# A change to a kernel

A Trainium2 kernel in raw Bass. Each change is traced through the code before it is run; then its result is given, and at the end why.

## The inputs

From the reference program:

~~~python
kernel_name = 'mk_adaln_d4_jaxref_r8_7a2975'
~~~

The reference program's inputs, by name, type and shape:

~~~text
L0_attn_x: float32 [8, 256, 128]
L0_attn_W_qkv: float32 [128, 384]
L0_attn_b_qkv: float32 [384]
L0_attn_W_out: float32 [128, 128]
L0_attn_b_out: float32 [128]
L0_ffn_norm1_w: float32 [128]
L0_ffn_norm2_w: float32 [128]
L0_ffn_Wq: float32 [128, 128]
L0_ffn_Wdkv: float32 [64, 128]
L0_ffn_Wuk: float32 [128, 64]
L0_ffn_Wuv: float32 [128, 64]
L0_ffn_Wo: float32 [128, 128]
L0_ffn_ln_g: float32 [64]
L0_ffn_ln_b: float32 [64]
L0_ffn_gate_w: float32 [4, 128]
L0_ffn_gate_b: float32 [4]
L0_ffn_W1: float32 [4, 512, 128]
L0_ffn_b1: float32 [4, 512]
L0_ffn_W2: float32 [4, 128, 512]
L0_ffn_b2: float32 [4, 128]
L0_c: float32 [8, 128]
L0_wmod: float32 [128, 768]
L1_attn_Wq: float32 [128, 128]
L1_attn_bq: float32 [128]
L1_attn_Wk: float32 [128, 128]
L1_attn_bk: float32 [128]
L1_attn_Wv: float32 [128, 128]
L1_attn_bv: float32 [128]
L1_attn_Wo: float32 [128, 128]
L1_attn_bo: float32 [128]
L1_attn_entropy_ema: float32 [16]
L1_attn_entropy_threshold: float32 [16]
L1_ffn_router_w: float32 [32, 128]
L1_ffn_router_bias: float32 [32]
L1_ffn_gate_w: float32 [32, 128, 128]
L1_ffn_up_w: float32 [32, 128, 128]
L1_ffn_down_w: float32 [32, 128, 128]
L1_ffn_sgate_w: float32 [512, 128]
L1_ffn_sup_w: float32 [512, 128]
L1_ffn_sdown_w: float32 [128, 512]
L1_c: float32 [8, 128]
L1_wmod: float32 [128, 768]
L2_attn_wq: float32 [128, 128]
L2_attn_bq: float32 [128]
L2_attn_wk: float32 [128, 128]
L2_attn_bk: float32 [128]
L2_attn_wv: float32 [128, 128]
L2_attn_bv: float32 [128]
L2_attn_wo: float32 [128, 128]
L2_attn_bo: float32 [128]
L2_ffn_proj: float32 [128, 16]
L2_ffn_C1: float32 [16, 64]
L2_ffn_Win1: float32 [129, 64]
L2_ffn_Wout1: float32 [512, 64]
L2_ffn_C2: float32 [16, 64]
L2_ffn_Win2: float32 [513, 64]
L2_ffn_Wout2: float32 [128, 64]
L2_c: float32 [8, 128]
L2_wmod: float32 [128, 768]
L3_attn_ln_gamma: float32 [128]
L3_attn_ln_beta: float32 [128]
L3_attn_w_qkv: float32 [128, 3072]
L3_attn_w_out: float32 [1024, 128]
L3_ffn_gate_w: float32 [1, 128, 8]
L3_ffn_experts: float32 [8, 128, 128]
L3_c: float32 [8, 128]
L3_wmod: float32 [128, 768]
~~~

## The kernel

This version passes the check below. Parts that the changes do not touch are left out, as marked.

~~~python
import numpy as np
from contextlib import ExitStack
import concourse.bass as bass
from concourse import mybir
F32 = mybir.dt.float32
BF16 = mybir.dt.bfloat16
I32 = mybir.dt.int32
ALU = mybir.AluOpType
ACT = mybir.ActivationFunctionType
AX = mybir.AxisListType
P = 128
B, S, D = 8, 256, 128
T = S // P
H = 16
HD = D // H
HPG = 2
NG = H // HPG
PARTS = 3
# ... lines 19 to 24 left out
E0, C0 = 4, 4
E1, TOP1, SH1 = 32, 4, 4
EA = E1 + SH1
DOWN_AT = 3 * D + 2 * E1 + 2 * EA * P
E2, R2, O2 = 16, 64, 4
E3 = 8
M3 = S // E3
ROUNDS3 = 8
# ... lines 33 to 49 left out
PHASES = ["l0_attn", "l0_ffn", "l1_attn", "l1_ffn", "l2_attn", "l2_ffn", "l3_attn", "l3_ffn", "l3_out"]
WEIGHED = PHASES[:-1]
PAIRS = B // 2
PASSES = {**dict.fromkeys(PHASES, B), "l1_ffn": PAIRS, "l2_ffn": PAIRS, "l3_ffn": 1, "l3_out": PAIRS}
# ... lines 54 to 78 left out
class Signal:
    def __init__(self, sem, per, passes=PASSES, before=0):
        self.sem, self.per = sem, per
        self.base = {}
        total = before
        for ph in PHASES:
            self.base[ph] = total
# ... lines 86 to 92 stand in the diff
RUNS = {"l0_attn": (0, 2 * B), "l2_attn": (2 * B, B)}
MODS = {"l0_attn": 0, "l1_attn": 6, "l2_attn": 8}
# ... lines 95 to 101 left out
GROUP = H // 2
PV_COLS = 32
COL_GROUPS = P // PV_COLS
PV_STEP = COL_GROUPS * PV_COLS + HD + 1
ROUNDS = GROUP // COL_GROUPS
# ... lines 107 to 119 left out
    def __init__(self, sem, per, first=0):
        self.sem, self.per, self.first = sem, per, first
    def __call__(self, m, n):
        return (m - self.first) * self.per + n
def adaln_program(nc, x_in, c_in, const_in, ali_in, weights_in, out):
    ctx = ExitStack()
    with ctx:
        def sb(name, shape, dt=F32):
            return ctx.enter_context(nc.sbuf_tensor(name, shape, dt))
        def signal(name, **per):
            return Signal(ctx.enter_context(nc.semaphore(name)), per)
        def wide_signal(name, **per):
            return Signal(ctx.enter_context(nc.semaphore(name)), per, ONCE)
# ... lines 133 to 139 left out
        def C(name, rows=P):
            at, n = consts_at[name]
            return const[0:rows, at:at + n]
        places = {ph: offsets(COLUMNS[ph]) for ph in WEIGHED}
        region = [sb(f"weights{i}", [P, max(places[ph][1] for ph in WEIGHED[i::2])]) for i in range(2)]
        def W(ph, name, rows=P):
            at, n = places[ph][0][name]
            return region[WEIGHED.index(ph) % 2][0:rows, at:at + n]
        silu_c = sb("silu_c", [P, 4 * B])
        silu_b = sb("silu_b", [P, P])
        ones = sb("ones", [P, P])
        identb = sb("identb", [P, P], BF16)
# ... lines 152 to 168 left out
        gap = sb("gap", [P, 1])
# ... lines 170 to 178 left out
        kT = sb("kT", [P, NG3, S])
# ... lines 180 to 187 left out
        O = sb("O", [P, T, H * HD3])
        big = sb("big", [P, ROWS1, S])
        small = [sb(f"small{i}", [P, T * E1]) for i in range(10)]
# ... lines 191 to 216 left out
        masks3 = sb("masks3", [P, T, B, E3])
        gates_all = V[:, 0, :].rearrange("p (b d) -> p b d", b=B)
        N16 = B * T
        def rows(first, n):
            return big[:, first:first + n, :].rearrange("p r k -> p (r k)")
        feats = big[:, 0:B, :]
        normed = rows(8, 8).rearrange("p (j d) -> p j d", d=D)
        silu_8 = rows(16, 4).rearrange("p (b n) -> p b n", b=B)
# ... lines 225 to 229 left out
        one, total = rows(29, 1)[:, 0:N16], rows(29, 1)[:, N16:2 * N16]
        top8 = rows(29, 1)[:, 128:256].rearrange("p (j e) -> p j e", e=8)
        weights_all = rows(30, 2).rearrange("p (j e) -> p j e", e=E1)
        ranks_gate, ranks_z = big[:, 20:28, :], big[0:R2, 8:16, :]
        pair_feat = O[:, 0, 0:2 * S]
        pair_sum = O[:, 1, 0:2 * S].rearrange("p (j d) -> p j d", d=D)
        pair_weight = O[:, 0, 512:640].rearrange("p (j e) -> p j e", e=E1)
        pair_rank2 = O[R2:2 * R2, 0, 512:1024]
        colmax = sb("colmax", [P, T * B * E3])
# ... lines 239 to 244 stand in the diff
        staging = rows(16, 16)
        v_room = [staging[:, 1224 * i:1224 * (i + 1)] for i in range(3)] + [kT[:].rearrange("p g n -> p (g n)")[:, 0:1224]]
# ... lines 247 to 311 left out
        heads = dict.fromkeys(attn, H)
# ... lines 313 to 316 left out
        x_loaded, c_loaded, const_loaded, silu_done, masks_ready, stored = map(
            once, ("x_loaded", "c_loaded", "const_loaded", "silu_done", "masks_ready", "stored"))
        fixed_ready = once("fixed_ready")
        loaded = [once(f"weights_loaded_{ph}") for ph in WEIGHED]
# ... lines 321 to 328 stand in the diff
        wide_ready = wide_signal("wide_ready", **dict.fromkeys(wide, PAIRS))
        wide_turned = wide_signal("wide_turned", **dict.fromkeys(wide, PAIRS))
# ... lines 331 to 337 stand in the diff
        proj_psum = signal("proj_psum", **n_proj)
        qkv_ready = signal("qkv_ready", **n_qkv)
# ... lines 340 to 343 left out
        max_ready = signal("max_ready", **heads)
        probs_ready = signal("probs_ready", **heads)
# ... lines 346 to 352 stand in the diff
            tally(n, 1) for n in ("norm_var", "norm_rstd", "normed_ready", "norm_turned", "norm_feat"))
        qk_psum, qk_taken, value_psum, value_taken, parts_split = (
# ... lines 355 to 381 left out
        front_rstd = signal("front_rstd", **n_front_norm)
        front_ready = signal("front_ready", **n_front_turn)
# ... lines 384 to 392 stand in the diff
        keep_exp, keep_exped, keep_count = once("keep_exp"), once("keep_exped"), once("keep_count")
        down_loaded, sign_done = once("down_loaded"), once("sign_done")
        keys_taken, guess_ready = (signal(n, l1_attn=1) for n in ("keys_taken", "guess_ready"))
        guess_psum = signal("guess_psum", l1_attn=4)
# ... lines 397 to 403 stand in the diff
        bisect_step = signal("bisect_step", l1_attn=SEARCH_STEPS * BISECT_RAISES)
# ... lines 405 to 411 left out
        z_psum = Signal(ctx.enter_context(nc.semaphore("z_psum")), {"l2_ffn": 1}, before=PAIRS)
        z_ready = signal("z_ready", l2_ffn=1)
# ... lines 414 to 419 stand in the diff
        scaled = signal("scaled", l3_attn=H)
# ... lines 421 to 424 left out
        def both(row):
            return row.unsqueeze(1).to_broadcast([P, T, row.shape[1]])
# ... lines 427 to 444 left out
        def expand_half(queue, m, u):
            for i in range(HPG):
                for slot, of in enumerate(SLOTS):
                    to = slice(64 * i + HD * slot, 64 * i + HD * slot + HD)
                    at = slice((2 * i + u) * HD * HALF, (2 * i + u + 1) * HD * HALF)
                    queue.dma_start(stacks[m % STACKS][to, u * HALF:(u + 1) * HALF], pair_of(m, at, *of)).then_inc(stack_in[u].sem, 16)
# ... lines 451 to 477 left out
        def _(sp):
# ... lines 479 to 483 left out
            sp.dma_start(silu_c[:], c_in).then_inc(c_loaded, 16)
            sp.dma_start(const[:], const_in).then_inc(const_loaded, 16)
            sp.wait_ge(masks_ready, 6)
            sp.dma_start(future[64:P, :], future[0:64, :]).then_inc(masks_ready, 16)
            sp.dma_start(future_t[0:64, :], future_t[64:P, :]).then_inc(masks_ready, 16)
            sp.wait_ge(stacks_clear, 1)
            stage = staging.rearrange("p (g side n) -> p g side n", side=2, n=S)
            for i in range(HPG):
                at = 64 * i + STACK_ROWS
                sp.dma_start(stage[at:at + ALI_ROWS], ali_in[i].rearrange("r (g side n) -> r g side n", side=2, n=S)).then_inc(ali_loaded, 16)
            for i in range(HPG):
                sp.dma_start(stage[64 * i + MAX_ROW:64 * i + FULL_ROWS, :, 1, :], ones_f).then_inc(ali_loaded, 16)
            def expand_l1(b, ph="l1_attn"):
                sp.wait_ge(parts_ready.sem, parts_ready(ph, b, 1))
                for u in range(2):
                    if b:
                        sp.wait_ge(scores_psum.sem, scores_psum(ph, b - 1, (u + 1) * H // 2))
                    for i in range(HPG):
                        for slot, of in enumerate(SLOTS):
                            to = slice(64 * i + HD * slot, 64 * i + HD * slot + HD)
                            at = slice((2 * i + u) * HD * HALF, (2 * i + u + 1) * HD * HALF)
                            sp.dma_start(stack[to, u * HALF:(u + 1) * HALF], pair(at, *of)).then_inc(stacked[u].sem, 16)
            def expand_piped(ph):
                first, many = RUNS[ph]
                if ph == "l2_attn":
                    sp.wait_ge(stacks_clear, 8)
                    for st in stacks:
                        for i in range(HPG):
                            sp.dma_start(st[64 * i + MAX_ROW:64 * i + FULL_ROWS, :, 1, :], ones_h).then_inc(ali_loaded, 16)
                    sp.wait_ge(ali_loaded, 16 * HPG * (2 + STACKS))
                else:
                    sp.wait_ge(stacks_clear, 4)
                for m in range(first, first + many):
                    sp.wait_ge(parts_split.sem, parts_split(m, 1))
                    if B <= m < B + STACKS:
                        sp.wait_ge(turned_psum.sem, turned_psum(m - STACKS, NU))
                        for i in range(HPG):
                            at = 64 * i + STACK_ROWS
                            sp.dma_start(stacks[m % STACKS][at:at + ALI_ROWS, :, 0, :], no_bias).then_inc(bias_gone, 16)
                    for u in range(2 if m > first else 1):
                        if m > first:
                            sp.wait_ge(stack_in[u].sem, stack_in[u](m, 0))
                        if m >= first + STACKS:
                            sp.wait_ge(turned_psum.sem, turned_psum(m - STACKS, 3 * u + 3))
                        expand_half(sp, m, u)
            load(1)
            for i, ph in enumerate(WEIGHED):
                if 1 <= i < len(WEIGHED) - 1:
                    sp.wait_ge(pass_done.sem, pass_done(ph, 0, 1))
                    if ph == "l1_ffn":
                        n = places[ph][1]
                        sp.dma_start(region[i % 2][:, DOWN_AT:n], weights_in[ph][:, DOWN_AT:n]).then_inc(down_loaded, 16)
                    load(i + 1)
                if ph in RUNS:
                    expand_piped(ph)
# ... lines 539 to 547 stand in the diff
            nc.gpsimd.memset(future[:], 0.0).then_inc(masks_ready, 1)
            nc.gpsimd.memset(future_t[:], 0.0).then_inc(masks_ready, 1)
            pool.wait_ge(masks_ready, 3)
            nc.gpsimd.affine_select(out=identb[:], in_=identb[:], compare_op=ALU.not_equal, fill=1.0, base=0,
                                    pattern=[[-1, P]], channel_multiplier=1).then_inc(masks_ready, 1)
            nc.gpsimd.affine_select(out=future[:], in_=future[:], compare_op=ALU.is_ge, fill=MASKED, base=0,
                                    pattern=[[-1, P]], channel_multiplier=1).then_inc(masks_ready, 1)
            nc.gpsimd.affine_select(out=future_t[:], in_=future_t[:], compare_op=ALU.is_ge, fill=MASKED, base=0,
# ... lines 556 to 560 left out
            def l3_scale(h, ph="l3_attn"):
# ... lines 562 to 565 left out
                nc.gpsimd.tensor_tensor(row, row, rinv[:, h % H, :].unsqueeze(2).to_broadcast([P, T, S]), ALU.mult).then_inc(scaled.sem, 1)
            def l3_rope_sum(n, j, ph="l3_attn"):
# ... lines 568 to 571 left out
                to = (queries3, keys3)[j][:, n % SLOTS3, :]
                nc.gpsimd.tensor_tensor(to, turns3[j][0], turns3[j][1], ALU.add).then_inc(qkv_ready.sem, 1)
# ... lines 574 to 596 left out
            def split_max(m, u):
# ... lines 598 to 602 left out
                to = nmax_parts[u].rearrange("p (t i r a) -> p t i r a", t=T, i=HPG, r=PARTS)
# ... lines 604 to 621 left out
            def prepare_piped(ph):
                if ph == "l0_attn":
                    pool.wait_ge(stacks_clear, 4)
                for i in range(2):
                    for t in range(T):
                        link(nc.gpsimd.memset(v_padded[i][t][:, 0:H * PV_COLS], 0.0))
                        for u in range(2):
                            at = u * GROUP * PV_COLS
                            to = v_padded[i][t][:, at:at + ROUNDS * PV_STEP].rearrange("p (i c) -> p i c", i=ROUNDS)[:, :, HD:HD + COL_GROUPS * PV_COLS]
# ... lines 631 to 695 left out
            def guess(b, ph="l1_attn"):
                value, step = guesses[b % 3][:, 0, :], guesses[b % 3][:, 1, :]
# ... lines 698 to 708 left out
            def start_ends(b, ph="l1_attn"):
                at, step = b % 2, guesses[b % 3][:, 1, :]
# ... lines 711 to 781 left out
            for ph in WEIGHED:
# ... lines 783 to 795 left out
                if ph == "l3_ffn":
                    pool.wait_ge(routes_ready, 1)
                    nc.gpsimd.partition_all_reduce(colmax[:], routes[:].rearrange("p t b e -> p (t b e)"), P,
                                                   bass.bass_isa.ReduceOp.max).then_inc(sink_max, 1)
        @block.tensor
        def _(pe):
            mm = nc.tensor.matmul
# ... lines 803 to 817 stand in the diff
                        last = nc.tensor.transpose(pb[2 + u][:, i * P:(i + 1) * P], normed[:, 4 * u + i, :], C("ident"))
                    last.then_inc(wide_turned.sem, 1)
                n = W(ph, logits).shape[1]
                for u in range(PAIRS):
                    pe.wait_ge(wide_feat.sem, wide_feat(ph, 0, u + 1))
                    for j in range(4 * u, 4 * u + 4):
                        last = mm(pb[1][:, j * n:(j + 1) * n], feats[:, j // T, j % T * P:(j % T + 1) * P], W(ph, logits),
                                  start=True, stop=True)
                last.then_inc(wide_logits.sem, 1)
            def mod_piped(ph):
                pe.wait_ge(pass_done.sem, pass_done(ph, 0, 1))
                layer = PHASES.index(ph) // 2
# ... lines 830 to 839 left out
            def mod_ffn(ph="l0_ffn"):
# ... lines 841 to 848 left out
                nc.tensor.transpose(pb[7][0:64, 3 * P:4 * P], W(ph, "lnb"), C("ident")).then_inc(mod_psum, 1)
# ... lines 850 to 911 left out
            def turn_max(m, u):
# ... lines 913 to 931 left out
                rows = PARTS * GROUP
# ... lines 933 to 943 left out
                    last = nc.tensor.transpose(pb[6][:, t * P:(t + 1) * P], xb[:, t, :], C("ident"))
# ... lines 945 to 963 left out
                    last = nc.tensor.transpose(pb[6][0:64, t * P:(t + 1) * P], front_n[:, t, 0:64], C("ident"))
# ... lines 965 to 991 left out
                        last = nc.tensor.transpose(pb[7][:, at:at + P], o_rows[u][:, t * P:(t + 1) * P], C("ident"))
# ... lines 993 to 996 left out
                    last = nc.tensor.transpose(pb[7][:, t * P:(t + 1) * P], o_tokens[:, t * D:(t + 1) * D], C("ident"))
# ... lines 998 to 1008 left out
                    last = nc.tensor.transpose(pb[7][:, t * P:(t + 1) * P], nb[:, t, :], C("ident"))
# ... lines 1010 to 1102 left out
            def l1_modulation(ph="l1_attn"):
                pe.wait_ge(pass_done.sem, pass_done(ph, 0, 1))
                layer = PHASES.index(ph) // 2
# ... lines 1106 to 1120 left out
                    last = nc.tensor.transpose(pb[0][:, t * P:(t + 1) * P], xb[:, t, :], C("ident"))
# ... lines 1122 to 1135 left out
                    last = nc.tensor.transpose(pb[5][:, t * P:(t + 1) * P], compact[:, 1, t * P:(t + 1) * P], C("ident"))
# ... lines 1137 to 1179 left out
                        last = nc.tensor.transpose(pb[6 + h % 2][:, at], row_of(b, 2 * h + t)[:, k * P:(k + 1) * P], C("ident"))
                last.then_inc(probsT_psum.sem, 1)
            def l1_weigh(b, h, ph="l1_attn"):
# ... lines 1183 to 1187 left out
                wide = HD + 1
# ... lines 1189 to 1203 left out
                    last = nc.tensor.transpose(pb[5][:, t * P:(t + 1) * P], tokens1[:, t, :], C("ident"))
# ... lines 1205 to 1262 left out
            def l1_ffn(p, ph="l1_ffn"):
# ... lines 1264 to 1287 left out
                        last = nc.tensor.transpose(pb[2 + u][0:E2, i * P:(i + 1) * P], mix[:, 4 * u + i, :], C("ident"))
# ... lines 1289 to 1300 left out
            def l2_ffn(p, following, ph="l2_ffn"):
# ... lines 1302 to 1316 left out
                mm(pb[7][:, 0:3 * D], silu_b[:], W(ph, "wmod"), start=True, stop=True).then_inc(front_mod.sem, 1)
# ... lines 1318 to 1322 left out
                    last = nc.tensor.transpose(pb[7][:, t * P:(t + 1) * P], front_n[:, t, :], C("ident"))
# ... lines 1324 to 1380 left out
            def l3_project_out(b, t, ph="l3_attn"):
# ... lines 1382 to 1387 left out
                if t == T - 1:
                    last.then_inc(out_psum.sem, 1)
            def l3_attn(ph="l3_attn"):
                pe.wait_ge(pass_done.sem, pass_done(ph, 0, 0))
# ... lines 1392 to 1414 left out
            def l3_route():
                for r in range(ROUNDS3):
                    pe.wait_ge(sink_next, r + 1)
                    for t in range(T):
                        last = mm(pb[0][:, 0:B * E3], ones[:], routes[:, t].rearrange("p b e -> p (b e)"), start=t == 0, stop=t == T - 1)
                    last.then_inc(sink_sum, 1)
                pe.wait_ge(sink_next, ROUNDS3 + 1)
                for t in range(T):
                    last = nc.tensor.transpose(pb[1][0:B * E3, t * P:(t + 1) * P], routes[:, t].rearrange("p b e -> p (b e)"), C("ident"))
                last.then_inc(sink_sum, 1)
                pe.wait_ge(sink_next, ROUNDS3 + 2)
                n = B * E3
# ... lines 1427 to 1442 stand in the diff
            pe.wait_ge(loaded[0], 16)
# ... lines 1444 to 1448 left out
            wide_front("l1_ffn", "router")
# ... lines 1450 to 1458 left out
            with pe.Fori(0, PAIRS - 1) as p:
                l2_ffn(p, p + 1)
            l2_ffn(PAIRS - 1, None)
            pe.wait_ge(loaded[6], 16)
            l3_attn()
# ... lines 1464 to 1471 stand in the diff
            count = [0]
            def step(ins):
                count[0] += 1
                ins.then_inc(dve_step.sem, 1)
            def settle(ph, b):
                dve.wait_ge(dve_step.sem, dve_step(ph, b, count[0]))
            def settle_apart(ph, b):
                settle(ph, b)
# ... lines 1480 to 1489 left out
            def front_row(ph, b):
                front_count[0] = 0
                if b == 0:
                    dve.wait_ge(pass_done.sem, pass_done(ph, 0, 0))
# ... lines 1494 to 1497 left out
                layer = PHASES.index(ph) // 2
                V_.tensor_copy(silu_b[:], silu_c[:, bass.ds(b + layer * B, 1)].to_broadcast([P, P])).then_inc(front_silu.sem, 1)
# ... lines 1500 to 1511 left out
            def front_modulate(ph, b):
                dve.wait_ge(front_feat.sem, front_feat(ph, b, 1))
                shift, scale, gate = (mod3[:, j * D:(j + 1) * D] for j in range(3))
# ... lines 1515 to 1526 left out
            def wide_step_of(ins):
                wide_count[0] += 1
                ins.then_inc(wide_step, 1)
            def wide_settle():
# ... lines 1531 to 1538 stand in the diff
                wide_step_of(V_.memset(gap[:], 0.0))
                for j in range(N16):
                    wide_step_of(V_.bn_aggr(wide_moments[:, j, :], wide_stats[:, j, :]))
                wide_settle()
                V_.tensor_scalar(wide_var, wide_moments[:, :, 1], LN_EPS, None, ALU.add).then_inc(wide_var_ready.sem, 1)
# ... lines 1544 to 1549 stand in the diff
                    if j % 4 == 3:
                        last.then_inc(wide_ready.sem, 1)
            def wide_gates(ph):
                dve.wait_ge(wide_mod.sem, wide_mod(ph, 0, 2))
                half = lambda v, u: v[:, u * 4 * D:(u + 1) * 4 * D]
                for u in range(2):
                    wide_step_of(V_.tensor_scalar(half(gate_mag, u), pb[6 + u][:], -1.0, 0.25, ALU.mult, ALU.max))
                    wide_step_of(V_.tensor_scalar(half(gate_two, u), pb[6 + u][:], 0.0, 2.0, ALU.is_ge, ALU.mult))
                wide_settle()
                for u in range(2):
                    wide_step_of(V_.tensor_tensor(half(gate_mag, u), pb[6 + u][:], half(gate_mag, u), ALU.max))
                wide_settle()
                wide_step_of(V_.scalar_tensor_tensor(gates_all, gate_two.rearrange("p (b d) -> p b d", b=B), 1.0,
                                                     gate_mag.rearrange("p (b d) -> p b d", b=B), ALU.subtract, ALU.mult))
# ... lines 1564 to 1573 left out
            def take_pair(ph, p):
                V_.tensor_copy(pair_feat.rearrange("p (r k) -> p r k", r=2), big[:, bass.ds(p * 2, 2), :]).then_inc(pair_ready.sem, 1)
# ... lines 1576 to 1642 left out
                    dve.wait_ge(pass_done.sem, pass_done("l0_ffn", (m - H_RING) % B, 2))
# ... lines 1644 to 1737 left out
            def mod_piped(ph):
                layer = PHASES.index(ph) // 2
# ... lines 1740 to 1764 left out
            def max_piped(m, k):
# ... lines 1766 to 1770 left out
                to = nmax_t[:, t, h0:h0 + 1024 // n].rearrange("p (a i) -> p i a", i=HPG)
# ... lines 1772 to 1779 left out
            def values_piped(m):
# ... lines 1781 to 1786 left out
                for t in range(T):
                    for u in range(2):
                        at = u * GROUP * PV_COLS
                        to = v_padded[m % 2][t][:, at:at + ROUNDS * PV_STEP].rearrange("p (i c) -> p i c", i=ROUNDS)[:, :, 0:COL_GROUPS * PV_COLS]
                        to = to.rearrange("p i (a c) -> p i a c", a=COL_GROUPS)[:, :, :, 0:HD]
# ... lines 1792 to 1797 left out
            def tokens_piped(m):
# ... lines 1799 to 1803 left out
                for i in range(ROUNDS):
                    to = o_tokens.rearrange("p (x i a d) -> p x i a d", i=ROUNDS, a=COL_GROUPS, d=HD)[:, :, i]
# ... lines 1806 to 1884 left out
                def then(ins):
                    n[0] += 1
                    ins.then_inc(keep_count, 1)
                    dve.wait_ge(keep_count, n[0])
# ... lines 1889 to 1919 left out
                def then(ins, it):
                    raised[0] += 1
                    ins.then_inc(bisect_step.sem, 1)
                    dve.wait_ge(bisect_step.sem, bisect_step(ph, b, raised[0]) + it * BISECT_RAISES)
# ... lines 1924 to 1971 left out
            def l1_modulation(ph="l1_attn"):
                layer = PHASES.index(ph) // 2
# ... lines 1974 to 2132 left out
            def weighed(b, ph="l1_attn"):
# ... lines 2134 to 2136 left out
                wide = H * (HD + 1)
# ... lines 2138 to 2288 left out
            def take_pair_first(ph):
                dve.wait_ge(wide_feat.sem, wide_feat(ph, 0, 1))
                V_.tensor_copy(pair_feat.rearrange("p (r k) -> p r k", r=2), feats[:, 0:2, :]).then_inc(pair_ready.sem, 1)
            def l1_ffn(p, following, ph="l1_ffn"):
# ... lines 2293 to 2328 left out
            def end_pair(ph, p):
                settle(ph, p)
                step(V_.tensor_tensor(by_row(pair_sum), by_row(pair_sum), pair_gates(p), ALU.mult))
                settle(ph, p)
                V_.tensor_tensor(pair_rows(p), pair_rows(p), pair_sum, ALU.add).then_inc(pass_done.sem, 1)
                assert count[0] == DVE_STEPS[ph], f"NSTEPS main {ph} {count[0]}"
# ... lines 2335 to 2417 left out
            def l2_ffn(p, following, ph="l2_ffn"):
# ... lines 2419 to 2449 left out
            def l3_max(h, ph="l3_attn"):
# ... lines 2451 to 2453 left out
                V_.tensor_reduce(nmax[:, h % H, :], tiles(pb[h % 3][:]), AX.X, ALU.max, negate=True).then_inc(max_ready.sem, 1)
# ... lines 2455 to 2465 left out
            def l3_end(b, ph="l3_attn"):
                dve.wait_ge(out_psum.sem, out_psum(ph, b, 1))
                if b:
                    dve.wait_ge(pass_done.sem, pass_done(ph, b, 0))
                V_.tensor_copy(sum_b[:], tiles(pb[7][:, S:S + T * D])).then_inc(out_taken.sem, 1)
                dve.wait_ge(out_taken.sem, out_taken(ph, b, 1))
# ... lines 2472 to 2474 left out
                V_.tensor_tensor(row, row, sum_b[:], ALU.add).then_inc(pass_done.sem, 1)
# ... lines 2476 to 2506 left out
            def l3_ffn(ph="l3_ffn"):
                wide_front(ph)
# ... lines 2509 to 2515 stand in the diff
                n = [0]
                def then(ins):
                    n[0] += 1
                    ins.then_inc(sink_step, 1)
                    dve.wait_ge(sink_step, n[0])
                over_t = lambda v: v.unsqueeze(1).to_broadcast([P, T, B * E3])
                cols = routes[:].rearrange("p t b e -> p t (b e)")
                rows = routes[:].rearrange("p t b e -> p (t b) e")
                cs = colsum[:].rearrange("p b e -> p (b e)")
                over_e = lambda v: v.unsqueeze(2).to_broadcast([P, T * B, E3])
                dve.wait_ge(routes_ready, 1)
                dve.wait_ge(sink_max, 1)
                then(V_.tensor_tensor(cs, colmax[:, 0:B * E3], colmax[:, B * E3:], ALU.max))
# ... lines 2529 to 2534 stand in the diff
                    then(V_.tensor_reduce(rowsum3[:], rows, AX.X, ALU.add))
                    then(V_.reciprocal(best[:], rowsum3[:]))
                    V_.tensor_tensor(rows, rows, over_e(best[:]), ALU.mult).then_inc(sink_next, 1)
                R = B * E3
                gate, work, key, strict, seen, same, run, one = (qT[0:R, i, :] for i in range(8))
                top = small[9][0:R, 0:M3]
                dve.wait_ge(sink_sum, ROUNDS3 + 1)
# ... lines 2542 to 2558 left out
                then(V_.tensor_scalar(strict, strict, float(E3), -float(E3), ALU.mult, ALU.add))
                V_.scalar_tensor_tensor(key, strict, C("expert1", R), same, ALU.add, ALU.mult).then_inc(sink_next, 1)
                dve.wait_ge(sink_sum, ROUNDS3 + 2)
                keys = masks3[:].rearrange("p t b e -> p (t b) e")
                won = colmax[:].rearrange("p (r e) -> p r e", e=E3)
# ... lines 2564 to 2597 stand in the diff
            dve.wait_ge(fixed_ready, 3)
            link(V_.memset(ones_f, 1.0))
# ... lines 2600 to 2604 left out
            V_.memset(gap[:], 0.0).then_inc(pass_done.sem, 1)
# ... lines 2606 to 2618 left out
            with dve.Fori(0, PAIRS - 1) as p:
                l2_ffn(p, p + 1)
            l2_ffn(PAIRS - 1, None)
            dve.wait_ge(loaded[6], 16)
            l3_attn()
# ... lines 2624 to 2633 stand in the diff
                act.wait_ge(wide_scaled.sem, wide_scaled(ph, 0, 1))
                for u in range(PAIRS):
                    act.wait_ge(wide_turned.sem, wide_turned(ph, 0, u + 1))
                    for i in range(2):
                        b = 2 * u + i
                        last = nc.scalar.activation(feats[:, b, :], pb[2 + u][:, i * S:(i + 1) * S], ACT.Identity,
                                                    bias=shift_8[:, b:b + 1], scale=scale_8[:, b:b + 1])
# ... lines 2641 to 2663 left out
            def take_normed(m):
# ... lines 2665 to 2668 left out
                if is_ffn(m):
                    bias, scale = zero_n, norm1_n
                else:
                    bias, scale = shift_n[:, b:b + 1], scale_n[:, b:b + 1]
                nc.scalar.activation(feat_ring[:, m % FEATS, :], pb[6][:, 0:S], ACT.Identity, bias=bias, scale=scale).then_inc(norm_feat.sem, 1)
            def take_latent(m):
# ... lines 2675 to 2677 left out
                nc.scalar.activation(latent_ring[0:64, m % FEATS, :], pb[6][0:64, 0:S], ACT.Identity,
                                     bias=latent_shift, scale=latent_scale).then_inc(latent_feat.sem, 1)
            def take_post(m):
                act.wait_ge(post_turned.sem, post_turned(m, 1))
                if is_ffn(m - 1):
                    act.wait_ge(rise_psum.sem, rise_psum(m - 1, 2 * E0))
                nc.scalar.activation(next_feat[:], pb[7][:, 0:S], ACT.Identity, bias=zero_n, scale=norm2_n).then_inc(post_feat.sem, 1)
            def relu(m, e, ph="l0_ffn"):
# ... lines 2686 to 2689 left out
                for u in range(2):
                    act.wait_ge(rise_psum.sem, rise_psum(m, 2 * e + u + 1))
                    for c in range(2):
                        at = e * C0 + 2 * u + c
                        last = nc.scalar.activation(hid[:, e % 2, 2 * u + c, :], pb[2 * (e % 2) + u][:, c * S:(c + 1) * S], ACT.Relu,
                                                    bias=W(ph, "b1")[:, at:at + 1])
# ... lines 2696 to 2739 left out
            def l1_exps(b, h, ph="l1_attn"):
# ... lines 2741 to 2744 left out
                for t in range(T):
                    last = nc.scalar.activation(row_of(b, h * T + t), bank[:, t * S:(t + 1) * S], ACT.Exp,
                                                bias=nmax[:, h, t:t + 1], accum_out=sums_of(b)[:, h, t:t + 1])
# ... lines 2748 to 2839 left out
            def l1_ffn(p, ph="l1_ffn"):
# ... lines 2841 to 2854 left out
            def l2_ffn(p, ph="l2_ffn"):
                act.wait_ge(z_psum.sem, z_psum(ph, p, 0))
                for c in range(O2):
                    act.wait_ge(hid_psum.sem, hid_psum(ph, p, c + 1))
                    nc.scalar.activation(gelus(c), pb[2 + c][:], ACT.Gelu).then_inc(hid_ready.sem, 1)
# ... lines 2860 to 2865 left out
            def l3_exps(h, ph="l3_attn"):
# ... lines 2867 to 2870 left out
                for t in range(T):
                    last = nc.scalar.activation(probs3[h % SLOTS3][:, t * S:(t + 1) * S], pb[h % 3][:, t * S:(t + 1) * S], ACT.Exp,
                                                bias=nmax[:, h % H, t:t + 1], accum_out=rowsum[:, h % H, t:t + 1])
# ... lines 2874 to 2887 left out
            def l3_take_weighed(n, ph="l3_attn"):
                b, g = of3(n)
                act.wait_ge(pv_done.sem, pv_done(ph, b, g + 1))
                if g == 0 and b >= 2:
                    act.wait_ge(out_psum.sem, out_psum(ph, b - 2, 1))
                nc.scalar.activation(feats3[b % 2][:, g, :], pb[6][:, 0:S], ACT.Copy).then_inc(o_feat.sem, 1)
            def l3_attn(ph="l3_attn"):
                l3_take_modulation(0)
                l3_take_front(0)
                for n in range(0, N3 + 3):
# ... lines 2898 to 2908 left out
                        l3_exps(2 * n + 1)
                    if there(n - 1):
# ... lines 2911 to 2916 stand in the diff
            l1_attn()
            l1_front()
            with act.Fori(0, PAIRS) as p:
                l1_ffn(p)
            piped("l2_attn")
            l2_front()
            with act.Fori(0, PAIRS) as p:
# ... lines 2924 to 2929 stand in the diff
    out["first"] = np.tile(np.arange(E0, 0, -1.0), (P, 1))
    out["order8"] = np.tile(np.arange(LEFT), (P, 1))
    k = np.arange(1, E2 + 1)
    out["karange"], out["kinv"] = np.tile(k, (P, 1)), np.tile(1.0 / k, (P, 1))
    out["expert1"] = (row % E3 + 1)[:, None]
# ... lines 2935 to 3014 left out
    for i, ph in enumerate(WEIGHED):
# ... lines 3016 to 3039 left out
    for ph in WEIGHED:
# ... lines 3041 to 3047 left out
~~~

## The check

Each version is built for the chip and then run in the instruction-level simulator with its race detector on. The run must end, and the outputs must be finite and agree with the reference within bounds. A version can fail by a data race, a semaphore race, a deadlock, NaN or inf, wrong values, a read of memory that it has not written, or a refusal by the build. The simulator fills memory that was never written with NaN and refuses most reads of bytes that still belong to an earlier tile.

## Change 1, to the kernel above

~~~diff
--- before.py
+++ after.py
@@ -86,7 +86,7 @@
             total += per.get(ph, 0) * passes[ph]
     def __call__(self, ph, b, n):
         return b * self.per[ph] + (self.base[ph] + n)
-DVE_STEPS = {"l1_ffn": 4, "l2_ffn": 3, "l3_attn": 1, "l3_out": 36}
+DVE_STEPS = {"l1_ffn": 4, "l2_ffn": 3, "l3_attn": 1}
 FRONT_STEPS = {"l3_attn": 24}
 N3 = B * NG3
 PIPED = {"l0_attn": 0, "l0_ffn": B, "l2_attn": 2 * B}
@@ -239,6 +239,12 @@
         colsum = sb("colsum", [P, B, E3])
         rowsum3 = sb("rowsum3", [P, T * B])
         best = sb("best", [P, T * B])
+        gates_col, mag_col, two_col = (small[1][:, i * B:(i + 1) * B] for i in range(3))
+        no_shift, numbers = small[1][:, 24:25], small[1][:, 32:32 + E3]
+        winner = small[0][:, 0:N16 // 2].bitcast(BF16)
+        masked = [rows(8 + 2 * e, 2) for e in range(E3)]
+        gated = [kT[:, 4 + 2 * i:6 + 2 * i, :].rearrange("p g n -> p (g n)") for i in range(2)]
+        OUT_BANKS3 = (6, 7, 0, 1)
         ps = ctx.enter_context(nc.psum_tensor("bank", [P, 8, 512], F32))
         pb = [ps[:, i, :] for i in range(8)]
         stacks = [stack] + [halves(big[:, 8 * i:8 * i + 8, :]).rearrange("p (g side) n -> p g side n", side=2) for i in range(2)]
@@ -321,8 +327,8 @@
         pass_done = signal("pass_done", **every)
         wide = ("l1_ffn", "l2_ffn", "l3_ffn")
         wide_step = once("wide_step")
-        wide_silu = wide_signal("wide_silu", **dict.fromkeys(wide, 1))
-        wide_mod = wide_signal("wide_mod", **dict.fromkeys(wide, 2))
+        wide_silu = wide_signal("wide_silu", l1_ffn=1, l2_ffn=1)
+        wide_mod = wide_signal("wide_mod", l1_ffn=2, l2_ffn=2, l3_ffn=1)
         n_wide_norm = {"l1_ffn": 1, "l2_ffn": 2, "l3_ffn": 1}
         wide_var_ready = wide_signal("wide_var_ready", **n_wide_norm)
         wide_rstd_ready = wide_signal("wide_rstd_ready", **n_wide_norm)
@@ -331,7 +337,7 @@
         wide_scaled = wide_signal("wide_scaled", **dict.fromkeys(wide, 1))
         wide_feat = wide_signal("wide_feat", **dict.fromkeys(wide, PAIRS))
         wide_logits = wide_signal("wide_logits", **dict.fromkeys(wide, 1))
-        pair_ready = signal("pair_ready", l1_ffn=1, l2_ffn=1, l3_out=1)
+        pair_ready = signal("pair_ready", l1_ffn=1, l2_ffn=1)
         tok_ready = signal("tok_ready", **n_turn)
         turned = signal("turned", **n_turn)
         feat_ready = signal("feat_ready", **n_turn)
@@ -346,7 +352,7 @@
         probsT_psum = signal("probsT_psum", **heads)
         probsT_ready = signal("probsT_ready", **heads)
         pv_done = signal("pv_done", **pairs)
-        out_psum = signal("out_psum", l1_attn=1, l2_ffn=1, l3_attn=1)
+        out_psum = signal("out_psum", l1_attn=1, l2_ffn=1, l3_attn=1, l3_out=1)
         silu_spread, mod_psum, mod_taken, pad_clear, link_dve, link_pool = map(
             once, ("silu_spread", "mod_psum", "mod_taken", "pad_clear", "link_dve", "link_pool"))
         norm_var, norm_rstd, normed_ready, norm_turned, norm_feat = (
@@ -384,9 +390,9 @@
         front_turned = signal("front_turned", **n_front_turn)
         front_feat = signal("front_feat", l1_attn=1, l3_attn=2)
         hid_psum = signal("hid_psum", l1_ffn=EA, l2_ffn=O2)
-        hid_ready = signal("hid_ready", l0_ffn=E0 * 2, l1_ffn=EA, l2_ffn=O2)
+        hid_ready = signal("hid_ready", l0_ffn=E0 * 2, l1_ffn=EA, l2_ffn=O2, l3_out=E3)
         silu_g = signal("silu_g", l1_ffn=EA)
-        expert_psum = signal("expert_psum", l0_ffn=E0, l1_ffn=EA, l3_out=2)
+        expert_psum = signal("expert_psum", l0_ffn=E0, l1_ffn=EA, l3_out=E3)
         expert_used = signal("expert_used", l0_ffn=E0, l1_ffn=EA)
         relu_done = Tally(hid_ready.sem, 2 * E0, B)
         fall_psum, fall_used = (Tally(n.sem, E0, B) for n in (expert_psum, expert_used))
@@ -397,7 +403,7 @@
         guess_taken = signal("guess_taken", l1_attn=3)
         start_asked, start_ready, ends_ready, over_ready = (
             signal(n, l1_attn=1) for n in ("start_asked", "start_ready", "ends_ready", "over_ready"))
-        out_taken = signal("out_taken", l1_attn=1, l3_attn=1)
+        out_taken = signal("out_taken", l1_attn=1, l3_attn=1, l3_out=1)
         cand_ready, marked_ready = (signal(n, l1_attn=GROUPS) for n in ("cand_ready", "marked_ready"))
         mid_ready = signal("mid_ready", l1_attn=QUICK_STEPS)
         counts_act = signal("counts_act", l1_attn=QUICK_STEPS)
@@ -414,6 +420,7 @@
         rope_ready = signal("rope_ready", l3_attn=2 * NG3)
         v_psum = signal("v_psum", l3_attn=NG3)
         v_ready = signal("v_ready", l3_attn=NG3)
+        masked_ready, masked_used, gated_ready, rows_psum = hid_ready, expert_psum, out_taken, out_psum
         routes_ready = once("routes_ready")
         sink_max, sink_next, sink_sum, sink_step = map(once, ("sink_max", "sink_next", "sink_sum", "sink_step"))
         rinv_ready = signal("rinv_ready", l3_attn=NG3)
@@ -539,9 +546,10 @@
                 if ph == "l1_attn":
                     for b in range(B):
                         expand_l1(b)
-            sp.wait_ge(pass_done.sem, sum(PASSES.values()) + 1)
-            sp.dma_start(out.rearrange("b (t p) d -> p (b t) d", p=P), x[:]).then_inc(stored, 16)
-            sp.wait_ge(stored, 16)
+            for u in range(PAIRS):
+                sp.wait_ge(pass_done.sem, pass_done("l3_out", u, 2))
+                sp.dma_start(out[2 * u:2 * u + 2].rearrange("b (t p) d -> p (b t) d", p=P), x[:, 2 * T * u:2 * T * (u + 1), :]).then_inc(stored, 16)
+            sp.wait_ge(stored, 16 * PAIRS)
         @block.gpsimd
         def _(pool):
             nc.gpsimd.memset(identb[:], 0.0).then_inc(masks_ready, 1)
@@ -803,15 +811,16 @@
             def wide_front(ph, logits):
                 pe.wait_ge(pass_done.sem, pass_done(ph, 0, 1))
                 layer = PHASES.index(ph) // 2
-                for j in range(2):
+                for j in range(3 if ph == "l3_ffn" else 2):
                     last = mm(pb[0][:, j * B:(j + 1) * B], W(ph, "wmod")[:, j * D:(j + 1) * D],
                               silu_c[:, layer * B:(layer + 1) * B], start=True, stop=True)
                 last.then_inc(wide_mod.sem, 1)
-                pe.wait_ge(wide_silu.sem, wide_silu(ph, 0, 1))
-                for b in range(B):
-                    last = mm(pb[6 + b // 4][:, b % 4 * D:(b % 4 + 1) * D], silu_8[:, b, :], W(ph, "wmod")[:, 2 * D:3 * D],
-                              start=True, stop=True)
-                last.then_inc(wide_mod.sem, 1)
+                if ph != "l3_ffn":
+                    pe.wait_ge(wide_silu.sem, wide_silu(ph, 0, 1))
+                    for b in range(B):
+                        last = mm(pb[6 + b // 4][:, b % 4 * D:(b % 4 + 1) * D], silu_8[:, b, :], W(ph, "wmod")[:, 2 * D:3 * D],
+                                  start=True, stop=True)
+                    last.then_inc(wide_mod.sem, 1)
                 for u in range(PAIRS):
                     pe.wait_ge(wide_ready.sem, wide_ready(ph, 0, u + 1))
                     for i in range(4):
@@ -1427,16 +1436,30 @@
                 for t in range(T):
                     last = nc.tensor.transpose(pb[0][:, t * n:(t + 1) * n], qT[0:n, 2, t * P:(t + 1) * P], C("ident", n)[:, 0:n])
                 last.then_inc(sink_sum, 1)
-            def l3_out(p, ph="l3_out"):
-                pe.wait_ge(pair_ready.sem, pair_ready(ph, p, 1))
-                for r in range(2):
-                    if r:
-                        pe.wait_ge(pass_done.sem, pass_done(ph, p, 1))
-                    for t in range(T):
-                        for j in range(2):
-                            last = mm(pb[4 * r + 2 * t + j][:], pair_feat[:, (r * T + t) * P:(r * T + t + 1) * P],
-                                      W("l3_ffn", "experts")[:, j * 512:(j + 1) * 512], start=True, stop=True)
-                    last.then_inc(expert_psum.sem, 1)
+            def l3_products(u):
+                for e in range(E3):
+                    pe.wait_ge(masked_ready.sem, masked_ready("l3_out", u, e + 1))
+                    mm(pb[OUT_BANKS3[u]][:], W("l3_ffn", "experts")[:, e * D:(e + 1) * D], masked[e], start=e == 0,
+                       stop=e == E3 - 1).then_inc(masked_used.sem, 1)
+            def l3_back(u):
+                pe.wait_ge(gated_ready.sem, gated_ready("l3_out", u, 1))
+                for j in range(2 * T):
+                    last = nc.tensor.transpose(pb[2 + u][:, j * P:(j + 1) * P], gated[u % 2][:, j * P:(j + 1) * P], C("ident"))
+                last.then_inc(rows_psum.sem, 1)
+            def l3_out():
+                pe.wait_ge(sink_next, ROUNDS3 + 3)
+                for u in range(PAIRS):
+                    for i in range(2):
+                        for t in range(T):
+                            j = t * B + 2 * u + i
+                            last = mm(pb[2 + u][:, (i * T + t) * P:(i * T + t + 1) * P], winner[:, j:j + 1].to_broadcast([P, P]), identb[:],
+                                      start=True, stop=True)
+                    last.then_inc(sink_sum, 1)
+                l3_products(0)
+                for u in range(1, PAIRS):
+                    l3_products(u)
+                    l3_back(u - 1)
+                l3_back(PAIRS - 1)
             pe.wait_ge(masks_ready, 6 + 2 * 16)
             pe.wait_ge(const_loaded, 16)
             pe.wait_ge(fixed_ready, 3)
@@ -1464,8 +1487,7 @@
             pe.wait_ge(loaded[7], 16)
             wide_front("l3_ffn", "gate")
             l3_route()
-            with pe.Fori(0, PAIRS) as p:
-                l3_out(p)
+            l3_out()
         @block.vector
         def _(dve):
             V_ = nc.vector
@@ -1531,8 +1553,7 @@
                 dve.wait_ge(wide_step, wide_count[0])
             def wide_front(ph):
                 dve.wait_ge(pass_done.sem, pass_done(ph, 0, 1))
-                layer = PHASES.index(ph) // 2
-                V_.tensor_copy(silu_8, silu_c[:, layer * B:(layer + 1) * B].unsqueeze(2).to_broadcast([P, B, P])).then_inc(wide_silu.sem, 1)
+                wide_step_of(V_.memset(no_shift, 0.0))
                 for j in range(N16):
                     wide_step_of(V_.bn_stats(wide_stats[:, j, :], x[:, j, :]))
                 wide_settle()
@@ -1544,6 +1565,12 @@
                 dve.wait_ge(wide_mod.sem, wide_mod(ph, 0, 1))
                 wide_step_of(V_.tensor_copy(shift_8, pb[0][:, 0:B]))
                 V_.tensor_scalar(scale_8, pb[0][:, B:2 * B], 1.0, None, ALU.add).then_inc(wide_scaled.sem, 1)
+                wide_step_of(V_.tensor_scalar(mag_col, pb[0][:, 2 * B:3 * B], -1.0, 0.25, ALU.mult, ALU.max))
+                wide_step_of(V_.tensor_scalar(two_col, pb[0][:, 2 * B:3 * B], 0.0, 2.0, ALU.is_ge, ALU.mult))
+                wide_settle()
+                wide_step_of(V_.tensor_tensor(mag_col, pb[0][:, 2 * B:3 * B], mag_col, ALU.max))
+                wide_settle()
+                wide_step_of(V_.scalar_tensor_tensor(gates_col, two_col, 1.0, mag_col, ALU.subtract, ALU.mult))
                 dve.wait_ge(wide_rstd_ready.sem, wide_rstd_ready(ph, 0, 1))
                 for j in range(N16):
                     last = V_.tensor_scalar(normed[:, j, :], x[:, j, :], wide_moments[:, j, 0:1], wide_rstd[:, j:j + 1], ALU.subtract, ALU.mult)
@@ -2509,7 +2536,6 @@
                 dve.wait_ge(wide_logits.sem, wide_logits(ph, 0, 1))
                 V_.tensor_scalar(routes[:].rearrange("p t b e -> p b t e"), pb[1][:, 0:N16 * E3].rearrange("p (b t e) -> p b t e", b=B, t=T),
                                  CLIP3, None, ALU.max).then_inc(routes_ready, 1)
-                wide_gates(ph)
                 wide_settle()
                 V_.memset(gap[:], 0.0).then_inc(pass_done.sem, 1)
             def l3_route():
@@ -2529,6 +2555,8 @@
                 then(V_.reciprocal(colmax[:, 0:B * E3], cs))
                 V_.tensor_tensor(cols, cols, over_t(colmax[:, 0:B * E3]), ALU.mult).then_inc(sink_next, 1)
                 for r in range(ROUNDS3):
+                    n[0] += 1
+                    V_.memset(numbers[:, r:r + 1], r + 1.0).then_inc(sink_step, 1)
                     dve.wait_ge(sink_sum, r + 1)
                     then(V_.reciprocal(cs, pb[0][:, 0:B * E3]))
                     then(V_.tensor_tensor(cols, cols, over_t(cs), ALU.mult))
@@ -2564,34 +2592,30 @@
                 then(V_.tensor_copy(masks3[:].rearrange("p t b e -> p (t b e)"), pb[0][:, 0:T * R]))
                 then(V_.tensor_reduce(best[:], keys, AX.X, ALU.max))
                 then(V_.tensor_tensor(won, keys, over_e(best[:]), ALU.is_equal))
-                then(V_.tensor_scalar(keys, keys, 0.0, None, ALU.is_gt))
-                then(V_.tensor_tensor(won, won, keys, ALU.mult))
-                then(V_.tensor_scalar(rows, rows, 0.5, None, ALU.is_gt))
-                then(V_.tensor_tensor(keys, won, rows, ALU.mult))
-            def l3_out(p, following, ph="l3_out"):
-                count[0] = 0
-                dve.wait_ge(pass_done.sem, pass_done(ph, p, 1))
-                step(V_.memset(gap[:], 0.0))
-                chosen = small[0][:, 0:2 * T * E3].rearrange("p (t b e) -> p t b e", t=T, b=2)
-                step(V_.tensor_copy(chosen, masks3[:, :, bass.ds(p * 2, 2), :]))
-                settle(ph, p)
-                for r in range(2):
-                    dve.wait_ge(expert_psum.sem, expert_psum(ph, p, r + 1))
-                    for e in range(E3):
-                        for t in range(T):
-                            o = pb[4 * r + 2 * t + e // 4][:, e % 4 * D:(e % 4 + 1) * D]
-                            w, to = chosen[:, t, r, e:e + 1], pair_sum[:, r * T + t, :]
-                            if e == 0:
-                                step(V_.tensor_scalar(to, o, w, None, ALU.mult))
-                            else:
-                                step(V_.scalar_tensor_tensor(to, o, w, to, ALU.mult, ALU.add))
-                        settle(ph, p)
-                    if r == 0:
-                        dve.wait_ge(expert_psum.sem, expert_psum(ph, p, 2))
-                        step(V_.memset(gap[:], 0.0))
-                        if following is not None:
-                            take_pair(ph, following)
-                end_pair(ph, p)
+                then(V_.scalar_tensor_tensor(won, keys, 0.0, won, ALU.is_gt, ALU.mult))
+                then(V_.scalar_tensor_tensor(won, rows, 0.5, won, ALU.is_gt, ALU.mult))
+                then(V_.tensor_tensor(won, won, numbers.unsqueeze(1).to_broadcast([P, N16, E3]), ALU.mult))
+                then(V_.tensor_reduce(best[:], won, AX.X, ALU.add))
+                V_.tensor_copy(winner, best[:]).then_inc(sink_next, 1)
+            def l3_masked(u):
+                dve.wait_ge(sink_sum, ROUNDS3 + 3 + u)
+                of_pair = feats[:, 2 * u:2 * u + 2, :].rearrange("p b k -> p (b k)")
+                for e in range(E3):
+                    if u:
+                        dve.wait_ge(masked_used.sem, masked_used("l3_out", u - 1, e + 1))
+                    V_.scalar_tensor_tensor(masked[e], pb[2 + u][:], e + 1.0, of_pair, ALU.is_equal, ALU.mult).then_inc(masked_ready.sem, 1)
+            def l3_add(u):
+                dve.wait_ge(rows_psum.sem, rows_psum("l3_out", u, 1))
+                of_pair = x[:, 2 * T * u:2 * T * (u + 1), :]
+                V_.tensor_tensor(of_pair, of_pair, pb[2 + u].rearrange("p (j d) -> p j d", d=D), ALU.add).then_inc(pass_done.sem, 1)
+            def l3_out():
+                l3_masked(0)
+                l3_masked(1)
+                l3_masked(2)
+                l3_add(0)
+                l3_masked(3)
+                for u in range(1, PAIRS):
+                    l3_add(u)
             V_.memset(ones[:], 1.0).then_inc(fixed_ready, 1)
             V_.memset(ones_e[:], 1.0).then_inc(fixed_ready, 1)
             V_.memset(minus_half[:], -0.5).then_inc(fixed_ready, 1)
@@ -2624,10 +2648,7 @@
             dve.wait_ge(loaded[7], 16)
             l3_ffn()
             l3_route()
-            take_pair_first("l3_ffn")
-            with dve.Fori(0, PAIRS - 1) as p:
-                l3_out(p, p + 1)
-            l3_out(PAIRS - 1, None)
+            l3_out()
         @block.scalar
         def _(act):
             def wide_front(ph):
@@ -2911,6 +2932,14 @@
                         l3_take_probsT(2 * n - 1)
                     if there(n - 2):
                         l3_take_weighed(n - 2)
+            def l3_gate(u):
+                act.wait_ge(masked_used.sem, masked_used("l3_out", u, E3))
+                if u >= 2:
+                    act.wait_ge(rows_psum.sem, rows_psum("l3_out", u - 2, 1))
+                for i in range(2):
+                    last = nc.scalar.activation(gated[u % 2][:, i * S:(i + 1) * S], pb[OUT_BANKS3[u]][:, i * S:(i + 1) * S], ACT.Identity,
+                                                bias=no_shift, scale=gates_col[:, 2 * u + i:2 * u + i + 1])
+                last.then_inc(gated_ready.sem, 1)
             act.wait_ge(c_loaded, 16)
             nc.scalar.activation(silu_c[:], silu_c[:], ACT.Silu).then_inc(silu_done, 1)
             piped("l0_attn")
@@ -2924,6 +2953,8 @@
                 l2_ffn(p)
             l3_attn()
             wide_front("l3_ffn")
+            for u in range(PAIRS):
+                l3_gate(u)
 def shape_constants():
     out = {"ident": np.eye(P)}
     row = np.arange(P)
~~~

### Trace

1. Inventory, in diff order.
- `DVE_STEPS` loses l3_out.
- New views: `gates_col`, `mag_col`, `two_col`, `no_shift`, `numbers` in small[1]; `winner` (bf16) in small[0]; `masked[e]` in big rows 8 to 23; `gated[i]` in kT groups 4 to 7. Output banks are 6, 7, 0, 1.
- `wide_silu` and `wide_mod` change for l3_ffn; `pair_ready` loses l3_out.
- `out_psum`, `hid_ready`, `expert_psum` and `out_taken` get l3_out counts 1, 8, 8, 1, with four aliases.
- SP stores four slices. PE `wide_front` makes a third 8-column product. PE gets `l3_products`, `l3_back` and `l3_out`.
- DVE `wide_front` drops `silu_8` and adds column gates. `l3_route` adds `numbers` and `winner`; `l3_masked` and `l3_add` are new. ACT gets `l3_gate`.

2. Sizes. Each small buffer has T*E1 = 64 columns. small[1] uses 0:8, 8:16, 16:24, 24:25 and 32:40. `winner` is 8 fp32 words, so 16 bf16 values. `masked[7] = rows(22, 2)` ends at row 24 of big. `v_room` needs 1224 kT columns, so NG3 is at least 5; two heads per `n` in `l3_exps(2 * n + 1)` with 16 heads gives NG3 = 8. Then `gated[1]` ends at group 8. The views fit.

3. Gates. PE writes pb[0] columns 0:8, 8:16, 16:24 and only then increments `wide_mod` once. DVE waits `wide_mod(ph, 0, 1)`. `mag_col` = max(-g, 0.25), settle, max with g, settle, times (two - 1): the old formula. Column 2u+i holds gate[d] for batch 2u+i, one value per feature partition. Later use of pb[0] by PE waits for `sink_next`, which follows the DVE reads. The last gate write is settled by `wide_settle()` in `l3_ffn`.

4. Could DVE `wide_front` also serve l1_ffn? PE `wide_front("l1_ffn", "router")` still waits `wide_silu(ph, 0, 1)`, and the edited DVE function no longer increments it. It would also read unwritten pb[0] columns 16:24. If l1 called this function, PE would stop there. The DVE calls around l1 (lines 2600 to 2618) and the l1 front are left out. The only printed DVE call is in `l3_ffn`. ACT calls a separate `l1_front()`, and PE's shared function got an explicit `if ph != "l3_ffn"`, whereas DVE's did not. This stays open: no printed line shows a second caller.

5. Route counts. `sink_next`: 1 before the rounds, 8 in them (9), key 10, winner 11 = ROUNDS3 + 3, which PE awaits. `sink_sum`: 8, then 9, then 10; the winner matmuls give 11 to 14, and `l3_masked(u)` waits 11 + u. The `numbers` memsets raise both n[0] and `sink_step`, so the next `then` waits for them as well. The 8 rounds fill all E3 = 8 columns with 1 to 8.

6. Winner values. `won` = equals-max, times keys > 0, times rows > 0.5, times expert number, then summed. The key carries `expert1` plus a multiple of 8, so a nonzero maximum is unique: the sum is e+1 or 0, exact in bf16. The row order is (t b). PE uses j = t*B + 2u + i: for u=0 it is 0, 8, 1, 9; for u=3 it is 6, 14, 7, 15. Output columns are (i*T+t)*128, the order of `feats` flattened as (b k).

7. Broadcast matmul. `winner[:, j:j+1].to_broadcast([P, P])` is the stationary operand and `identb` the moving one, both bf16. out[m,n] = sum over k of winner[k]*I[k,n] = winner[n] on every partition. Is step 0 legal? The Trainium skill's TensorE page gives fast weight load a column-step range of -1023 to 1024, which contains 0. Whether the builder has another view cannot be read here.

8. Products. `masked[e]` = (pb[2+u] == e+1)*feats has one PSUM and one SBUF input, a form the PSUM page permits for VectorE. The weights `experts[:, e*D:(e+1)*D]` match the old layout (e//4 block, e%4 slice). The result is [out feature, token]. Each output bank holds one group, with start at e=0 and stop at e=7; transposes between groups go to pb[2+u], so another start does not clear this group's written bits.

9. Masked reuse. `normed` occupied rows 8 to 15; PE's transposes of it precede feats, logits and the route, so they end before `sink_sum` 11. For u=1, `masked_used("l3_out", 0, e + 1)` guards each slot; for u=3, `(2, e+1)`. The wait names the matmul that read it.

10. Semaphore bases. `hid_ready` gets 64 (l0), 36*4 = 144 (l1), 16 (l2), so base 224 and last value 256. ACT's l2 loop increments four per pass, as declared. `expert_psum` kept its base. `out_psum` base is 8+4+8 = 20; `out_taken` base is 16. The producer of `hid_ready` changes from ACT to DVE and of `out_taken` from DVE to ACT. Can old and new increments mix? The new ones come after `sink_sum` 11 and after all of l3_attn, whose consumers fed that chain. Closed.

11. Gate and back. ACT waits `masked_used(u, 8)`, reads bank 6, 7, 0 or 1 and writes `gated[u % 2]`. At u=2 it waits `rows_psum(0)`, at u=3 `rows_psum(1)`: the transposes that read that buffer. PE overwrites pb[2+u] after `gated_ready(u)`, which implies all eight masked reads of that bank. Two engines therefore do not meet there. Banks 0 and 1 held route data last read by DVE before `sink_next` 11; 6 and 7 held l3_attn results consumed before the route.

12. Progress. DVE: m0, m1, m2, add0, m3, add1, add2, add3. PE: p0, p1, back0, p2, back1, p3, back2, back3. m1 needs p0's reads, m2 needs p1's, add0 needs back0 (gate 0 only), m3 needs p2, and p3 needs m3. gate 2 needs back0 and gate 3 needs back1, both earlier on PE. No cycle.

13. Output. The transposes give pb[2+u][token, j*128+d] with j = i*T+t; x rows are 4u + j. `pass_done("l3_out", u, 2)` is base + u + 2: the initial 1, earlier phases, and u+1 adds. At u=3 that equals `sum(PASSES.values()) + 1`. The stores touch disjoint slices; the only `stored` wait is the full 64, so the DMA page's warning about partial counts on a shared semaphore does not bite.

14. Weighing. No certain fault appears in the printed lines. The riskiest new access is PE's overwrite of pb[2+u] by `l3_back`; `pe.wait_ge(gated_ready.sem, gated_ready("l3_out", u, 1))` closes it. What remains is an unseen l1 caller of DVE `wide_front` (a hang) and a builder objection to the broadcast weight. The forecast is that the version passes.

Verdict before the run: it passes the check (chance of passing: 77 in 100).

### Result

The version deadlocked.

~~~text
DeadlockException: Deadlock detected!
simulate(): machine quiescent with 69 timeline(s) still parked — deadlock:
  core 0 I-10827: parked on SemWait { wait: SyncWait { sync_type: semaphore, id: 117, ant_name: Some("wide_silu"), wait_mode: sem_ge_imm, wait_value: Some(1), wait_reg: None }, receive_overhead_ns: 29 }
  core 0 I-22823: parked on SemWait { wait: SyncWait { sync_type: semaphore, id: 124, ant_name: Some("wide_feat"), wait_mode: sem_ge_imm, wait_value: Some(1), wait_reg: None }, receive_overhead_ns: 7 }
[cut]
~~~

## Trying a fix

Step 4 named this fault: PE is parked on `wide_silu` at 1, the `l1_ffn` count, and the `wide_feat` wait at 1 follows from it. DVE `wide_front` likely serves `l1_ffn` too. Restore its `silu_8` copy there; restrict `no_shift` and the column gates to `l3_ffn`.

~~~diff
--- before.py
+++ after.py
@@ -1554,5 +1554,9 @@
             def wide_front(ph):
                 dve.wait_ge(pass_done.sem, pass_done(ph, 0, 1))
-                wide_step_of(V_.memset(no_shift, 0.0))
+                if ph == "l3_ffn":
+                    wide_step_of(V_.memset(no_shift, 0.0))
+                else:
+                    layer = PHASES.index(ph) // 2
+                    V_.tensor_copy(silu_8, silu_c[:, layer * B:(layer + 1) * B].unsqueeze(2).to_broadcast([P, B, P])).then_inc(wide_silu.sem, 1)
                 for j in range(N16):
                     wide_step_of(V_.bn_stats(wide_stats[:, j, :], x[:, j, :]))
@@ -1566,10 +1570,11 @@
                 wide_step_of(V_.tensor_copy(shift_8, pb[0][:, 0:B]))
                 V_.tensor_scalar(scale_8, pb[0][:, B:2 * B], 1.0, None, ALU.add).then_inc(wide_scaled.sem, 1)
-                wide_step_of(V_.tensor_scalar(mag_col, pb[0][:, 2 * B:3 * B], -1.0, 0.25, ALU.mult, ALU.max))
-                wide_step_of(V_.tensor_scalar(two_col, pb[0][:, 2 * B:3 * B], 0.0, 2.0, ALU.is_ge, ALU.mult))
-                wide_settle()
-                wide_step_of(V_.tensor_tensor(mag_col, pb[0][:, 2 * B:3 * B], mag_col, ALU.max))
-                wide_settle()
-                wide_step_of(V_.scalar_tensor_tensor(gates_col, two_col, 1.0, mag_col, ALU.subtract, ALU.mult))
+                if ph == "l3_ffn":
+                    wide_step_of(V_.tensor_scalar(mag_col, pb[0][:, 2 * B:3 * B], -1.0, 0.25, ALU.mult, ALU.max))
+                    wide_step_of(V_.tensor_scalar(two_col, pb[0][:, 2 * B:3 * B], 0.0, 2.0, ALU.is_ge, ALU.mult))
+                    wide_settle()
+                    wide_step_of(V_.tensor_tensor(mag_col, pb[0][:, 2 * B:3 * B], mag_col, ALU.max))
+                    wide_settle()
+                    wide_step_of(V_.scalar_tensor_tensor(gates_col, two_col, 1.0, mag_col, ALU.subtract, ALU.mult))
                 dve.wait_ge(wide_rstd_ready.sem, wide_rstd_ready(ph, 0, 1))
                 for j in range(N16):
~~~

The `l1_ffn` front again raises `wide_silu` once, as PE awaits, and no longer touches `small[1]` or columns 16:24 of `pb[0]`. The `l3_ffn` path keeps the column gates. `wide_count` rises only with emitted steps, so both paths settle correctly. The l3 tail never ran in the failed simulation; an alias in left-out lines or a race there is the remaining risk, but its printed counts agree. Chance of passing: 84 in 100.

The patched version passed the check.

The pass bears out the restored `silu_8` copy and increment as the cure; the patched version was not run on a chip. That the vector queue's `wide_front` serves `l1_ffn` was a guess at left-out lines, which the pass supports. No run tested the hunk that confines the column gates to `l3_ffn` alone, so its need is not proven. The patch adds no wait and gives up no part of the change.

## Why change 1 failed

The deciding rule comes from the code: a wait needs an increment that reaches its value, in every phase that waits. Before the change the vector queue's `wide_front` raised the semaphore for whichever phase it was given, which protected every caller. The Trainium skill's page on debugging hangs lists unsatisfiable semaphore waits as a cause, so a chip would hang too (not run).

The trace in hindsight. Step 4 found the place and the consequence, "PE would stop there", but left it open because no second vector caller was printed; step 14 then forecast a pass. The printed code pointed the other way. The vector function takes `ph`, `wide_silu` keeps `l1_ffn=1`, the tensor queue calls its own front for `l1_ffn`, and the deleted line was the only printed increment. `n_wide_norm` also gives `l1_ffn` and `l3_ffn` the same count, as a shared body would.

Step 4's "unwritten" is too strong: this phase's two products skip columns 16:24, but earlier phases may have filled them. Step 7 took legality from the column-step range for fast weight load, which is a condition for that speed mode and not a rule on operands. The broadcast weight also stands in the patched version, which passed, so the builder and simulator accept it. The counts recomputed in steps 5, 10 and 13 hold.

To carry over. When a change specialises a helper that takes a phase argument, list every phase for which the partner engine still waits, and find a surviving increment for each. Where the only visible increment is deleted while one phase's wait stays, treat the change as a likely deadlock until another producer is shown.
